# A change to a kernel

A Trainium2 kernel in raw Bass. Each change is traced through the code before it is run; then its result is given, and at the end why.

## The inputs

From the reference program:

~~~python
kernel_name = 'mk_hybrid_d2_jaxref_r8_84f127'
~~~

The reference program's inputs, by name, type and shape:

~~~text
L0_attn_a_x: float32 [2, 1024, 128]
L0_attn_a_x_r: float32 [128]
L0_attn_a_x_w: float32 [128]
L0_attn_a_x_k: float32 [128]
L0_attn_a_x_v: float32 [128]
L0_attn_a_x_a: float32 [128]
L0_attn_a_x_b: float32 [128]
L0_attn_a_x_g: float32 [128]
L0_attn_a_W_r: float32 [128, 128]
L0_attn_a_W_w: float32 [128, 128]
L0_attn_a_W_k: float32 [128, 128]
L0_attn_a_W_v: float32 [128, 128]
L0_attn_a_W_a: float32 [128, 128]
L0_attn_a_W_b: float32 [128, 128]
L0_attn_a_W_g: float32 [128, 128]
L0_attn_a_W_o: float32 [128, 128]
L0_attn_a_b_o: float32 [128]
L0_attn_a_gn_w: float32 [128]
L0_attn_a_gn_b: float32 [128]
L0_attn_b_gamma1: float32 [128]
L0_attn_b_beta1: float32 [128]
L0_attn_b_wq: float32 [128, 16, 8]
L0_attn_b_wk: float32 [128, 16, 8]
L0_attn_b_wv: float32 [128, 16, 8]
L0_attn_b_wo: float32 [16, 8, 128]
L0_attn_b_w1: float32 [128, 512]
L0_attn_b_b1: float32 [512]
L0_attn_b_w2: float32 [512, 128]
L0_attn_b_b2: float32 [128]
L0_ffn_W_router: float32 [128, 4]
L0_ffn_W1: float32 [4, 128, 512]
L0_ffn_b1: float32 [4, 512]
L0_ffn_Wo: float32 [512, 128]
L0_ffn_bo: float32 [128]
L0_ffn_ln_gamma: float32 [128]
L0_ffn_ln_beta: float32 [128]
L1_attn_a_Wq: bfloat16 [1024, 128]
L1_attn_a_bq: bfloat16 [1024]
L1_attn_a_Wk: bfloat16 [1024, 128]
L1_attn_a_bk: bfloat16 [1024]
L1_attn_a_Wv: bfloat16 [1024, 128]
L1_attn_a_bv: bfloat16 [1024]
L1_attn_a_Wo: bfloat16 [128, 1024]
L1_attn_a_bo: bfloat16 [128]
L1_attn_b_in_proj_w: float32 [128, 544]
L1_attn_b_conv_k: float32 [4, 1, 544]
L1_attn_b_conv_b: float32 [544]
L1_attn_b_theta: float32 [1, 1, 32, 8, 1]
L1_attn_b_decay_slopes: float32 [28]
L1_attn_b_anchor_slopes: float32 [4]
L1_attn_b_score_scale: float32 [32]
L1_attn_b_deriv_logits: float32 [3]
L1_attn_b_W_re: float32 [8, 8]
L1_attn_b_W_im: float32 [8, 8]
L1_attn_b_norm_scale: float32 [16]
L1_attn_b_out_proj_w: float32 [256, 128]
L1_ffn_Wq: float32 [128, 2560]
L1_ffn_Wkv: float32 [128, 5120]
L1_ffn_Ws: float32 [128, 40]
L1_ffn_Wd: float32 [128, 40]
L1_ffn_Wo: float32 [64, 640]
~~~

## The kernel

This version passes the check below. Parts that the changes do not touch are left out, as marked.

~~~python
from contextlib import ExitStack, contextmanager
import concourse.bass as bass
import numpy as np
from concourse import mybir
F32 = mybir.dt.float32
BF16 = mybir.dt.bfloat16
ALU = mybir.AluOpType
ACT = mybir.ActivationFunctionType
AX = mybir.AxisListType
P = 128
BATCH = 2
SEQ = 1024
# ... lines 13 to 30 left out
        before = self.n
# ... lines 32 to 41 left out
        sb = lambda name, shape, dt=F32: ctx.enter_context(nc.sbuf_tensor(name, shape, dt))
# ... lines 43 to 102 left out
def act_copy_transposed(core, act, dst, full, empty, turn=0):
# ... lines 104 to 106 left out
def load_stage(core):
    nc = core.nc
    with ExitStack() as ctx:
# ... lines 110 to 112 left out
        def _(sp):
            sp.dma_start(core.x[:], core.dram["x"].rearrange("b (t p) c -> p (b t) c", p=P)).then_inc(loaded, 16)
            sp.dma_start(core.ident[:], core.dram["identity"]).then_inc(loaded, 16)
            sp.wait_ge(loaded, 32)
def store_stage(core):
    nc = core.nc
    with nc.semaphore("result_out") as stored, nc.Block() as block:
        @block.sync
        def _(sp):
            sp.dma_start(core.dram["out"].rearrange("b (t p) c -> p (b t) c", p=P), core.x[:]).then_inc(stored, 16)
            sp.wait_ge(stored, 16)
def rwkv_stage(core):
# ... lines 125 to 137 left out
    with ExitStack() as ctx:
        sb = lambda name, shape, dt=F32: ctx.enter_context(nc.sbuf_tensor(tag + name, shape, dt))
# ... lines 140 to 208 left out
        def _(sp):
            for dst, src in ((weights[:], d["rw_w"].rearrange("k c n -> c k n")), (mix[:], d["rw_mix"]), (pool2[:], d["rw_pool2"]),
                             (spread2[:], d["rw_spread2"])):
                sp.dma_start(dst, src).then_inc(first_in, 16)
            for dst, src in ((give[:], d["rw_give"]), (same[:], d["rw_same"]), (eye[:], d["rw_eye"]), (pick[:], d["rw_pick"]),
                             (head[:], d["head_mask"]), (gn[:], d["rw_gn"]), (bo[:], d["rw_bo"].partition_broadcast(P))):
                sp.dma_start(dst, src).then_inc(rest_in, 16)
# ... lines 216 to 645 left out
def routed_ffn_stage(core, tag):
    nc, d = core.nc, core.dram
    E, I = 4, 512
# ... lines 649 to 652 left out
    with ExitStack() as ctx:
        sb = lambda name, shape, dt=F32: ctx.enter_context(nc.sbuf_tensor(tag + name, shape, dt))
# ... lines 655 to 684 left out
        def _(sp):
            sp.dma_start(w_router[:], d["W_router"]).then_inc(router_in, 16)
            sp.dma_start(w1[:], d["W1"].rearrange("e c i -> c e i")).then_inc(w1_in, 16)
            sp.wait_ge(b1_clear, 1)
            for part in range(PARTS):
                sp.dma_start(b1[part * GAP:part * GAP + E], d["b1"]).then_inc(b1_in, 16)
            for dst, src in ((wo[:], d["Wo"].rearrange("(j p) c -> p j c", p=P)), (bo[:], d["bo"].partition_broadcast(P)),
                             (gamma[:], d["gamma"].partition_broadcast(P)), (beta[:], d["beta"].partition_broadcast(P))):
                sp.dma_start(dst, src).then_inc(rows_in, 16)
# ... lines 694 to 892 left out
def linear_attention_stage(core):
# ... lines 894 to 900 left out
    with ExitStack() as ctx:
        sb = lambda name, shape, dt=F32: ctx.enter_context(nc.sbuf_tensor(tag + name, shape, dt))
# ... lines 903 to 941 left out
        def _(sp):
            with nc.allow_non_contiguous_dma("a scale and a bias per partition"):
                sp.dma_start(gamma[:], d["la_gamma"].unsqueeze(1)).then_inc(gamma_in, 16)
                sp.dma_start(beta[:], d["la_beta"].unsqueeze(1)).then_inc(gamma_in, 16)
            for dst, src in ((wq[:], d["la_wq"]), (wkv[:, 0:P], d["la_wk"]), (wkv[:, P:2 * P], d["la_wv"])):
                sp.dma_start(dst, src).then_inc(qkv_in, 16)
            for dst, src in ((head[:], d["head_mask"]), (wo[:], d["la_wo"]), (w1[:], d["la_w1"]),
                             (b1[:], d["la_b1"].rearrange("(j p) -> p j", p=P)),
                             (w2[:], d["la_w2"].rearrange("(j p) c -> p j c", p=P)), (b2[:], d["la_b2"].partition_broadcast(P))):
                with nc.allow_non_contiguous_dma("a bias per partition"):
                    sp.dma_start(dst, src).then_inc(rows_in, 16)
# ... lines 953 to 1251 left out
    def __init__(self, core, ctx, tag, homes, on_pool, sums, on_dve=(), deep=1):
        nc = self.nc = core.nc
        self.core = core
# ... lines 1255 to 1259 left out
        sb = lambda name, shape, dt=F32: ctx.enter_context(nc.sbuf_tensor(tag + name, shape, dt))
# ... lines 1261 to 1330 left out
        b, n = j // self.T % 2, 4 * j + 2 * h + 1
        for pool, ready in ((True, self.lo_pool), (False, self.lo_dve)):
            if any(self.on_pool[g % 4] == pool for g in (n - 1, n)):
                pe.wait_ge(ready, self.groups_on(pool, n))
        self.wait_copied(pe, n - 1)
        self.wait_copied(pe, n)
        if h == self.deep - 1 and j:
            pe.wait_ge(self.o_ready, j)
        if h == 0 and j % self.T == 0:
            pe.wait_ge(self.v_split, j // self.T + 1)
        at = (j % 2) * 130 + h * 65
        pt_hi, p_lo = self.pt_hi[:, j % self.deep], self.p_lo[:, j % self.deep]
        for k in range(self.T):
            block = slice(k * P, (k + 1) * P)
            for i, (p, v) in enumerate(((pt_hi, self.v_hi), (pt_hi, self.v_lo), (p_lo, self.v_hi))):
                ins = self.nc.tensor.matmul(self.sums[:, at:at + 65], p[:, h, block], v[:, b, k, h, :],
                                            start=(k == 0 and i == 0), stop=(k == self.T - 1 and i == 2))
        ins.then_inc(self.av_done, 1)
    def act_copy(self, act, j, h, g):
        n = 4 * j + 2 * h + g
        act.wait_ge(self.pt_full, n + 1)
        if j >= self.deep:
            act.wait_ge(self.av_done, 2 * (j - self.deep) + h + 1)
        self.nc.scalar.copy(self.pt[:, j % self.deep, h, g * CHUNK:(g + 1) * CHUNK], self.core.ps[self.home(n)]).then_inc(self.pt_copied, 1)
    def dve_copy(self, dve, j, h, g):
        n = 4 * j + 2 * h + g
        dve.wait_ge(self.pt_full, n + 1)
        if j >= self.deep:
            dve.wait_ge(self.av_done, 2 * (j - self.deep) + h + 1)
        self.nc.vector.tensor_copy(self.pt[:, j % self.deep, h, g * CHUNK:(g + 1) * CHUNK], self.core.ps[self.home(n)]).then_inc(self.pt_copied_dve, 1)
    def act_exp(self, act, j, h):
        act.wait_ge(self.max_ready, 2 * j + h + 1)
        if j >= 2:
            act.wait_ge(self.pt_full, 4 * (j - 2) + 2 * h + 2)
        self.nc.scalar.activation(self.p[:, j % 2, h, :], self.core.banks[:, 2 * h:2 * h + 2, :], ACT.Exp,
                                  bias=self.negmax[:, h:h + 1]).then_inc(self.exp_done, 1)
    def dve_max(self, dve, j, h):
        dve.wait_ge(self.s_full, 2 * j + h + 1)
        self.nc.vector.tensor_reduce(self.negmax[:, h:h + 1], self.core.banks[:, 2 * h:2 * h + 2, :], AX.XY, ALU.max,
                                     negate=True).then_inc(self.max_ready, 1)
    def dve_lo(self, dve, j, h, g):
        n, part = 4 * j + 2 * h + g, slice(g * CHUNK, (g + 1) * CHUNK)
        self.wait_copied(dve, n)
        self.nc.vector.tensor_tensor(self.p_lo[:, j % self.deep, h, part], self.core.ps[self.home(n)], self.pt_hi[:, j % self.deep, h, part],
                                     ALU.subtract).then_inc(self.lo_dve, 1)
    def pool_lo(self, pool, j, h, g):
        n, part = 4 * j + 2 * h + g, slice(g * CHUNK, (g + 1) * CHUNK)
        self.wait_copied(pool, n)
        self.nc.gpsimd.tensor_tensor(self.p_lo[:, j % self.deep, h, part], self.pt[:, j % self.deep, h, part],
                                     self.pt_hi[:, j % self.deep, h, part], ALU.subtract).then_inc(self.lo_pool, 1)
    def dve_normalise(self, dve, j, steps):
        dve.wait_ge(self.av_done, min(2 * j + 1 + self.deep, 2 * steps))
        at = (j % 2) * 130
        o = self.sums[:, at:at + 130].rearrange("p (h c) -> p h c", h=2)
        self.nc.vector.reciprocal(self.recip[:], o[:, :, 64]).then_inc(self.recip_ready, 1)
        dve.wait_ge(self.recip_ready, j + 1)
        self.nc.vector.tensor_tensor(self.o[:, j // self.T % 2, j % self.T], o[:, :, 0:64], self.core.col(self.recip[:], 64),
                                     ALU.mult).then_inc(self.o_ready, 1)
    def act_split_values(self, act, unit, ready):
        act.wait_ge(*ready)
        act.wait_ge(self.ones_ready, 1)
        self.nc.scalar.copy(self.v_hi[:, unit % 2], self.v[:]).then_inc(self.v_split_hi, 1)
    def pool_split_values(self, pool, unit):
        pool.wait_ge(self.v_split_hi, unit + 1)
        self.nc.gpsimd.tensor_tensor(self.v_lo[:, unit % 2], self.v[:], self.v_hi[:, unit % 2], ALU.subtract).then_inc(self.v_split, 1)
def attention_stage(core):
    nc, d = core.nc, core.dram
    PAIRS = 8
    UNITS = PAIRS * BATCH
    tag = "at_"
    with ExitStack() as ctx:
        sb = lambda name, shape, dt=F32: ctx.enter_context(nc.sbuf_tensor(tag + name, shape, dt))
        sem = lambda name: core.semaphore(ctx, tag + name)
        w = sb("w", [P, 3, PAIRS * P], BF16)
        bias_all, bias = sb("bias_all", [P, 2, PAIRS], BF16), sb("bias", [P, 2, PAIRS])
        bv = sb("bv", [P, PAIRS * P], BF16)
        wo_all = sb("wo_all", [P, PAIRS, P], BF16)
        wo = sb("wo", [P, PAIRS, P])
        bo = sb("bo", [P, P], BF16)
        rope = sb("rope", [P, 4, SEQ])
        xt_parts = sb("xt_parts", [P, 3, TOKENS], BF16)
        straight, crossed, swapped = (sb(n, [P, 4, CHUNK]) for n in ("straight", "crossed", "swapped"))
        o_t = sb("o_t", [P, SEQ])
        moments, stat = sb("moments", [P, TILES, 8]), sb("stat", [P, 2, TILES])
        rest = sb("rest", [P, 2, CHUNK])
        hs = HeadStream(core, ctx, tag, homes=lambda j: (4, 5, 4, 5), on_pool=((0, 0), (0, 1), (1, 0), (1, 1)), on_dve=((1, 1),), deep=2, sums=6)
        STEPS = UNITS * hs.T
        q_in, rope_in, rows_in, widened = sem("q_in"), sem("rope_in"), sem("rows_in"), sem("widened")
        var_ready, rstd_ready, normed = sem("var_ready"), sem("rstd_ready"), sem("normed")
        xt_full, hi_ready, mid_ready, rest_ready, lo_ready = (sem(n) for n in ("xt_full", "hi_ready", "mid_ready", "rest_ready", "lo_ready"))
        bias_ready, bo_added = sem("bias_ready"), sem("bo_added")
        proj_full = sem("proj_full")
        straight_ready, crossed_ready, swap_in = sem("straight_ready"), sem("crossed_ready"), [sem(f"swap_in{n}") for n in range(4)]
        q_ready, k_ready = sem("q_ready"), sem("k_ready")
        v_full, v_ready = sem("v_full"), sem("v_ready")
        ot_full, ot_ready = sem("ot_full"), sem("ot_ready")
        y_full, y_added = sem("y_full"), sem("y_added")
        dve_step = sem("dve_step")
        spare = core.ps[7]
        chunk_of = lambda c: slice(c * CHUNK, (c + 1) * CHUNK)
        tiles_of = lambda c: range(4 * c, 4 * c + 4)
        block = core.block(ctx)
# ... lines 1433 to 1438 stand in the diff
                             (bo[:], d["at_bo"].partition_broadcast(P))):
                sp.dma_start(dst, src).then_inc(rows_in, 16)
            for n in range(4 * UNITS):
                sp.wait_ge(crossed_ready, n + 1)
                if n >= 4:
                    sp.wait_ge(q_ready if n % 4 < 2 else k_ready, n // 4 * 2 - 1 + n % 2)
                for i in range(4):
                    sp.dma_start(swapped[32 * i:32 * i + 32, n % 4], crossed[32 * (i ^ 1):32 * (i ^ 1) + 32, n % 4]).then_inc(swap_in[n % 4], 16)
        @block.tensor
        def _(pe):
            def turn_tokens(c):
                pe.wait_ge(normed, c + 1)
                for t in range(4):
                    ins = nc.tensor.transpose(core.ps[4 + c][:, t * P:(t + 1) * P], core.xn[:, 4 * c + t, :], core.ident[:])
                ins.then_inc(xt_full, 1)
            def project(unit, n, out):
                pair, b = unit // BATCH, unit % BATCH
                if n < 4:
                    at = b * SEQ + n % 2 * CHUNK
                    for i in range(3):
                        ins = nc.tensor.matmul(out, w[:, n // 2, pair * P:(pair + 1) * P], xt_parts[:, i, at:at + CHUNK],
                                               start=(i == 0), stop=(i == 2))
                    ins.then_inc(proj_full, 1)
                else:
                    for t in range(4):
                        at = b * SEQ + (4 * (n - 4) + t) * P
                        for i in range(3):
                            ins = nc.tensor.matmul(out[:, t * P:(t + 1) * P], xt_parts[:, i, at:at + P],
                                                   w[:, 2, pair * P:(pair + 1) * P], start=(i == 0), stop=(i == 2))
                    ins.then_inc(v_full, 1)
            def project_beside(unit, n):
                if n == 0:
                    if unit == 1:
                        pe.wait_ge(lo_ready, CHUNKS)
                    else:
                        pe.wait_ge(v_ready, unit * 2)
                    if unit >= 3:
                        pe.wait_ge(y_added, (unit - 2) * 2)
                elif n <= 4:
                    pe.wait_ge(straight_ready, unit * 4 + n)
                else:
                    pe.wait_ge(v_ready, unit * 2 + 1)
                project(unit, n, spare)
            def output(unit, n):
                pair, b = unit // BATCH, unit % BATCH
                if n == 0:
                    pe.wait_ge(v_ready, 2 * min(unit + 3, UNITS))
                    if unit:
                        pe.wait_ge(y_added, unit * 2)
                    pe.wait_ge(hs.o_ready, (unit + 1) * hs.T)
                else:
                    pe.wait_ge(ot_ready, unit * 2 + min(n, 2))
                if n == 3:
                    pe.wait_ge(y_added, unit * 2 + 1)
                for t in range(4):
                    tile = 4 * (n % 2) + t
                    if n < 2:
                        ins = nc.tensor.transpose(spare[:, t * P:(t + 1) * P], hs.o[:, b, tile].rearrange("p h c -> p (h c)"),
                                                  core.ident[:])
                    else:
                        ins = nc.tensor.matmul(spare[:, t * P:(t + 1) * P], o_t[:, tile * P:(tile + 1) * P], wo[:, pair, :],
                                               start=True, stop=True)
                ins.then_inc(ot_full if n < 2 else y_full, 1)
            def beside(unit, t, second):
                if t < 4 and not second or t == 4:
                    if unit + 1 < UNITS:
                        project_beside(unit + 1, t + second)
                elif unit and (t in (5, 6) and not second or t == 7):
                    if unit == 1 and t == 5:
                        pe.wait_ge(widened, 1)
# ... lines 1509 to 1515 stand in the diff
            for n in range(4, 6):
                project(0, n, core.ps[n])
            turn_tokens(2)
            turn_tokens(3)
            pe.wait_ge(q_ready, 2)
            pe.wait_ge(k_ready, 2)
            hs.scores(pe, 0)
            for i in range(2):
                hs.transpose(pe, 0, 0, i, STEPS)
            for j in range(STEPS):
                unit, t = j // hs.T, j % hs.T
                if j + 1 < STEPS:
                    if t == hs.T - 1:
                        pe.wait_ge(q_ready, (unit + 2) * 2)
                        pe.wait_ge(k_ready, (unit + 2) * 2)
                    hs.scores(pe, j + 1)
                for i in range(2):
                    hs.transpose(pe, j, 1, i, STEPS)
                if j:
                    hs.values(pe, j - 1, 1)
                hs.values(pe, j, 0)
                beside(unit, t, 0)
                if j + 1 < STEPS:
                    for i in range(2):
                        hs.transpose(pe, j + 1, 0, i, STEPS)
                beside(unit, t, 1)
            hs.values(pe, STEPS - 1, 1)
            for n in range(4):
                output(UNITS - 1, n)
        @block.scalar
        def _(act):
            def root(c):
                act_tile_rstd(core, act, stat, tiles_of(c), var_ready, rstd_ready, c + 1)
            def high_part(c):
                act.wait_ge(xt_full, c + 1)
                nc.scalar.copy(xt_parts[:, 0, chunk_of(c)], core.ps[4 + c]).then_inc(hi_ready, 1)
            def middle_part(c):
                act.wait_ge(rest_ready, c + 1)
                nc.scalar.copy(xt_parts[:, 1, chunk_of(c)], rest[:, c % 2]).then_inc(mid_ready, 1)
            root(0)
            root(1)
            high_part(0)
            high_part(1)
            root(2)
            middle_part(0)
            middle_part(1)
            root(3)
            for c in range(2, 4):
                high_part(c)
            for c in range(2, 4):
                middle_part(c)
            def copy_outputs(unit, n):
                act.wait_ge(ot_full, unit * 2 + n + 1)
                nc.scalar.copy(o_t[:, n * CHUNK:(n + 1) * CHUNK], spare).then_inc(ot_ready, 1)
            for h in range(2):
                hs.act_exp(act, 0, h)
            hs.act_split_values(act, 0, (v_ready, 2))
            for i in range(2):
                hs.act_copy(act, 0, 0, i)
            for j in range(STEPS):
                unit, t = j // hs.T, j % hs.T
                hs.act_copy(act, j, 1, 0)
                if j + 1 < STEPS:
                    for h in range(2):
                        hs.act_exp(act, j + 1, h)
                    for i in range(2):
                        hs.act_copy(act, j + 1, 0, i)
                if t in (5, 6) and unit:
                    copy_outputs(unit - 1, t - 5)
                if t == 5 and unit + 1 < UNITS:
                    hs.act_split_values(act, unit + 1, (v_ready, (unit + 2) * 2))
            for n in range(2):
                copy_outputs(UNITS - 1, n)
        @block.gpsimd
        def _(pool):
            g = nc.gpsimd
            hs.fill(pool)
            pool.wait_ge(rows_in, 3 * 16)
            g.tensor_copy(wo[:], wo_all[:]).then_inc(widened, 1)
            def sum_halves(unit, n):
                pool.wait_ge(straight_ready, unit * 4 + n + 1)
                pool.wait_ge(swap_in[n], 64 * (unit + 1))
                g.tensor_tensor((hs.q if n < 2 else hs.kt)[:, unit % 2, chunk_of(n % 2)], straight[:, n], swapped[:, n],
                                ALU.add).then_inc(q_ready if n < 2 else k_ready, 1)
            for n in range(4):
                sum_halves(0, n)
            hs.pool_split_values(pool, 0)
            pool.wait_ge(normed, CHUNKS)
            g.tensor_tensor(core.x[:], core.x[:], core.row(bo[:]), ALU.add).then_inc(bo_added, 1)
            for j in range(STEPS):
                unit, t = j // hs.T, j % hs.T
                for i in range(2):
                    hs.pool_lo(pool, j, 0, i)
                hs.pool_lo(pool, j, 1, 0)
                if unit + 1 < UNITS:
                    if t in (2, 3, 4, 5):
                        sum_halves(unit + 1, t - 2)
                    if t == 6:
                        hs.pool_split_values(pool, unit + 1)
                hs.pool_lo(pool, j, 1, 1)
        @block.vector
        def _(dve):
            v = nc.vector
            step = Chain(dve, dve_step)
            def moments_of(c):
                tile_moments(core, step, core.x, moments, stat, tiles_of(c), 1e-5, var_ready)
            def normalise(c):
                dve.wait_ge(rstd_ready, c + 1)
                for t in tiles_of(c):
                    ins = v.tensor_scalar(core.xn[:, t, :], core.x[:, t, :], moments[:, t, 0:1], stat[:, 1, t:t + 1], ALU.subtract, ALU.mult)
                ins.then_inc(normed, 1)
            def rest_of(c):
                dve.wait_ge(hi_ready, c + 1)
                if c >= 2:
                    dve.wait_ge(mid_ready, c - 1)
                v.tensor_tensor(rest[:, c % 2], core.ps[4 + c], xt_parts[:, 0, chunk_of(c)], ALU.subtract).then_inc(rest_ready, 1)
            def low_part(c):
                dve.wait_ge(mid_ready, c + 1)
                v.tensor_tensor(xt_parts[:, 2, chunk_of(c)], rest[:, c % 2], xt_parts[:, 1, chunk_of(c)], ALU.subtract).then_inc(lo_ready, 1)
            def rotate(unit, n, src):
                pair = unit // BATCH
                dve.wait_ge(proj_full, unit * 4 + n + 1)
                if unit:
                    dve.wait_ge(q_ready if n < 2 else k_ready, unit * 2 - 1 + n % 2)
                    dve.wait_ge(swap_in[n], 64 * unit)
                v.scalar_tensor_tensor(out=crossed[:, n], in0=src, scalar=bias[:, n // 2, pair:pair + 1],
                                       in1=rope[:, 2 * (n // 2) + 1, chunk_of(n % 2)], op0=ALU.add, op1=ALU.mult).then_inc(crossed_ready, 1)
                v.scalar_tensor_tensor(out=straight[:, n], in0=src, scalar=bias[:, n // 2, pair:pair + 1],
                                       in1=rope[:, 2 * (n // 2), chunk_of(n % 2)], op0=ALU.add, op1=ALU.mult).then_inc(straight_ready, 1)
            def place_values(unit, n, src):
                pair = unit // BATCH
                if n == 0 and unit:
                    dve.wait_ge(hs.v_split, unit)
                dve.wait_ge(v_full, unit * 2 + n + 1)
                v.tensor_tensor(hs.v[:, 4 * n:4 * n + 4, :, 0:64], src.rearrange("p (t h c) -> p t h c", t=4, h=2),
                                bv[:, pair * P:(pair + 1) * P].rearrange("p (h c) -> p h c", h=2).unsqueeze(1).to_broadcast([P, 4, 2, 64]),
                                ALU.add).then_inc(v_ready, 1)
            def add_outputs(unit, n):
                dve.wait_ge(y_full, unit * 2 + n + 1)
                at = unit % BATCH * hs.T + 4 * n
                if unit >= BATCH:
                    dve.wait_ge(y_added, (unit - 1) * 2)
                else:
                    dve.wait_ge(bo_added, 1)
                v.tensor_tensor(core.x[:, at:at + 4, :], core.x[:, at:at + 4, :], spare.rearrange("p (t c) -> p t c", c=P),
                                ALU.add).then_inc(y_added, 1)
            moments_of(0)
            moments_of(1)
            normalise(0)
            normalise(1)
            dve.wait_ge(q_in, 2 * 16)
            v.tensor_copy(bias[:], bias_all[:]).then_inc(bias_ready, 1)
            moments_of(2)
            rest_of(0)
            rest_of(1)
            low_part(0)
            low_part(1)
            moments_of(3)
            normalise(2)
            normalise(3)
            dve.wait_ge(rope_in, 16)
            dve.wait_ge(bias_ready, 1)
            for n in range(4):
                rotate(0, n, core.ps[n])
            dve.wait_ge(rows_in, 3 * 16)
            for n in range(2):
                place_values(0, n, core.ps[4 + n])
            rest_of(2)
            rest_of(3)
            for h in range(2):
                hs.dve_max(dve, 0, h)
            low_part(2)
            low_part(3)
            for j in range(STEPS):
                unit, t = j // hs.T, j % hs.T
                if j + 1 < STEPS:
                    for h in range(2):
                        hs.dve_max(dve, j + 1, h)
                hs.dve_copy(dve, j, 1, 1)
                if j:
                    hs.dve_normalise(dve, j - 1, STEPS)
                if t < 4 and unit + 1 < UNITS:
                    rotate(unit + 1, t, spare)
                if t == 4 and unit + 1 < UNITS:
                    for n in range(2):
                        place_values(unit + 1, n, spare)
                if t == 7 and unit:
                    for n in range(2):
                        add_outputs(unit - 1, n)
            hs.dve_normalise(dve, STEPS - 1, STEPS)
            for n in range(2):
                add_outputs(UNITS - 1, n)
def expert_attention_stage(core, tag):
    nc, d = core.nc, core.dram
    H, E, D, TOP = 8, 5, 64, 3
    PAIRS = H // 2
    UNITS = PAIRS * BATCH
    ED = E * D
    ROWS_OUT = (P, P, ED - 2 * P)
    T = SEQ // P
    TOTAL = UNITS * T
    LEAD = T + 3
    EARLY = 6 * T + 4 * (LEAD - T)
    DVE_SUMS = (2, 4, 7)
    with ExitStack() as ctx:
        sb = lambda name, shape, dt=F32: ctx.enter_context(nc.sbuf_tensor(tag + name, shape, dt))
        sem = lambda name: core.semaphore(ctx, tag + name)
        w = sb("w", [P, 3 * H, ED])
        w_gate = sb("w_gate", [P, 2 * H * E])
        wo = sb("wo", [P, 3, P])
        moments, stat = sb("moments", [P, TILES, 8]), sb("stat", [P, 2, TILES])
        gate = sb("gate", [P, PAIRS, 2, 2 * TILES, E])
        mask = sb("mask", [P, PAIRS, 2, 2 * TILES, E])
        beats = [sb(f"beats{e}", [P, 6 * 2 * TILES, E - 1 - e]) for e in range(E - 1)]
        lost = sb("lost", [P, 6 * 2 * TILES, E - 1])
        scratch = sb("scratch", [P, 6 * 2 * ED])
        qk_product = scratch[:, 0:4 * 2 * ED].rearrange("p (t k h e c) -> p t k h e c", t=2, k=2, h=2, e=E)
        v_product = scratch[:, 4 * 2 * ED:6 * 2 * ED].rearrange("p (t h e c) -> p t h e c", t=2, h=2, e=E)
        tok = sb("tok", [P, 2, T, 2, D])
        routed = sb("routed", [P, 2, E, D])
        z = sb("z", [P, TILES, ED])
        z_t = sb("z_t", [P, 3, P])
        hs = HeadStream(core, ctx, tag, homes=lambda j: (4, 4, 0, 1) if j < TOTAL - T else (4, 6, 4, 6),
                        on_pool=((0, 0), (1, 1)), sums=5)
        STEPS = UNITS * T
        gate_in, first_in, rest_in = sem("gate_in"), sem("first_in"), sem("rest_in")
        var_ready, rstd_ready, normed = sem("var_ready"), sem("rstd_ready"), sem("normed")
        xt_full, xt_copied = sem("xt_full"), sem("xt_copied")
        gates_full, gates_ready, counts_clear = sem("gates_full"), sem("gates_ready"), sem("counts_clear")
        mask_ready, gates_applied = sem("mask_ready"), sem("gates_applied")
        proj_full = sem("proj_full")
        product_ready = sem("product_ready")
        tok_ready, tok_early, v_early = sem("tok_ready"), sem("tok_early"), sem("v_early")
        v_ready = sem("v_ready")
# ... lines 1750 to 1796 left out
        def _(sp):
            sp.dma_start(w_gate[:], d["ex_gate"]).then_inc(gate_in, 16)
            sp.dma_start(w[:].rearrange("p (k h) n -> p k h n", k=3)[:, :, 0:2],
                         d["ex_w"].rearrange("k c (h n) -> c k h n", n=ED)[:, :, 0:2]).then_inc(first_in, 16)
            for dst, src in ((w[:].rearrange("p (k h) n -> p k h n", k=3)[:, :, 2:H],
# ... lines 1802 to 1804 left out
                sp.dma_start(dst, src).then_inc(rest_in, 16)
# ... lines 1806 to 2167 left out
def ssm_stage(core):
# ... lines 2169 to 2178 left out
    with ExitStack() as ctx:
        sb = lambda name, shape, dt=F32: ctx.enter_context(nc.sbuf_tensor(tag + name, shape, dt))
# ... lines 2181 to 2231 left out
        def _(sp):
            sp.dma_start(w_in[:], d["ss_in"]).then_inc(w_loaded, 16)
            taps_all = d["ss_taps"].partition_broadcast(P)
            with nc.allow_non_contiguous_dma("taps of some channels"):
                sp.dma_start(taps[:, :, 0:P], taps_all[:, :, 0:P]).then_inc(first_taps, 16)
                sp.dma_start(taps[:, :, P:SCORES + K], taps_all[:, :, P:SCORES + K]).then_inc(other_taps, 16)
# ... lines 2238 to 2245 left out
            for dst, src in pairs:
                with nc.allow_non_contiguous_dma("small constants"):
                    sp.dma_start(dst, src).then_inc(loads, 16)
# ... lines 2249 to 2677 left out
        core = Core(nc, dram, ctx)
# ... lines 2679 to 2769 left out
~~~

## The check

Each version is built for the chip and then run in the instruction-level simulator with its race detector on. The run must end, and the outputs must be finite and agree with the reference within bounds. A version can fail by a data race, a semaphore race, a deadlock, NaN or inf, wrong values, a read of memory that it has not written, or a refusal by the build. The simulator fills memory that was never written with NaN and refuses most reads of bytes that still belong to an earlier tile.

## Change 1, to the kernel above

~~~diff
--- before.py
+++ after.py
@@ -1433,6 +1433,8 @@
         @block.sync
         def _(sp):
             sp.dma_start(w[:], d["at_w"].rearrange("k c n -> c k n")).then_inc(q_in, 16)
+            sp.wait_ge(q_in, 16)
+            sp.dma_start(xt_parts[:, 0, 0:128], w[:, 0, 0:128], transpose=True).then_inc(q_in, 16)
             sp.dma_start(bias_all[:], d["at_bias"]).then_inc(q_in, 16)
             sp.dma_start(rope[:], d["rope"].rearrange("k p s -> p k s")).then_inc(rope_in, 16)
             for dst, src in ((bv[:], d["at_bv"].partition_broadcast(P)), (wo_all[:], d["at_wo"].rearrange("(g p) c -> p g c", p=P)),
@@ -1509,7 +1511,7 @@
                     output(unit - 1, t - 5 + second)
             turn_tokens(0)
             turn_tokens(1)
-            pe.wait_ge(q_in, 2 * 16)
+            pe.wait_ge(q_in, 3 * 16)
             for n in range(4):
                 pe.wait_ge(lo_ready, n % 2 + 1)
                 project(0, n, core.ps[n])
~~~

### Trace

1. The diff, hunk by hunk.
   - Sync queue: after the `w` load come `sp.wait_ge(q_in, 16)` and a transposing DMA from `w[:, 0, 0:128]` to `xt_parts[:, 0, 0:128]`, which adds 16 to `q_in`. The `bias_all` load follows as before.
   - Tensor queue: `pe.wait_ge(q_in, 2 * 16)` becomes `3 * 16`.
   - No tile, bank or name is added. The vector queue's `dve.wait_ge(q_in, 2 * 16)` is not in the diff.

2. Is the new DMA legal? `w` and `xt_parts` are both `BF16`, so elements are 2 bytes. The block is 128 partitions by 128 columns, the destination is SBUF, and the issuer is sync. The Trainium skill's DMA page asks for a hardware descriptor queue, 2-byte data, partitions in a multiple of 16, an SBUF destination and 32-byte alignment. The slice starts at column 0 of its row; the base address is not printed. No other transposing DMA appears in the printed lines of this stage. Nothing printed calls for a refusal.

3. Is the source written? `w` is filled by the first DMA, which adds 16. At `sp.wait_ge(q_in, 16)` only that DMA has been issued on `q_in`, so 16 means all of `w` landed. This read closes.

4. Values of `q_in`, by hand: `w` takes it from 0 to 16, and sync passes its wait. Then the transpose (+16) and the `bias_all` load (+16) are issued back to back with no wait between them. The final value is 48.
   The tensor queue's 48 is the total, so it can be met only when all three have landed. That wait closes, and no wait here exceeds 48, so no deadlock follows from the count.

5. What does the vector queue's 32 mean now? The lines are `dve.wait_ge(q_in, 2 * 16)` and then `v.tensor_copy(bias[:], bias_all[:])`. Before the change, 32 was the total of `w` and `bias_all`. Now 16 from `w` is certain, and the other 16 can come from the transpose, from `bias_all`, or from a mixture of their per-engine increments.
   Could queue order make 32 mean something definite? The same page says that completion is not FIFO per issuing engine, and that two DMAs in flight sharing one semaphore can let a wait pass before either has fully landed. So 32 can be met by different increments. Even if the transpose always came first, 32 would then say nothing of `bias_all`, whose load would still be in flight when `bias` is copied. The suspicion stands: the wait is ambiguous, and the read after it is unordered with its producer.

6. Who else writes `xt_parts[:, 0, 0:128]`? `high_part(0)` on the scalar queue: `act.wait_ge(xt_full, 1)`, then a copy into `xt_parts[:, 0, chunk_of(0)]`, which covers those 128 columns.
   `xt_full` comes from `turn_tokens(0)`, which waits on `normed` 1. That comes from `normalise(0)`, which waits on `rstd_ready`. None of these waits on `q_in`. The tensor queue's wait for 48 stands after `turn_tokens(1)`, too late to hold back `high_part(0)`.
   So the scalar write and the DMA write are unordered: a second fault, a write-write data race. `rest_of(0)` on the vector queue also reads those columns. It sits after the wait for 32, which does not prove that the transpose has landed.

7. Would values be wrong if no detector spoke? If the transpose lands before the scalar copy, the copy overwrites all 128 columns and the result is right. If it lands later, piece 0 of the first token tile holds weights. That is possible, depending on timing.

8. Which fault is met first? The transpose and the `bias_all` load are in flight together soon after `w` lands, so the mixed increments on `q_in` come early.
   `normalise(0)` and `normalise(1)` are consecutive on the vector queue, and the wait for 32 comes right after them. In the same span the tensor queue has four transposes to finish before `high_part(0)` can write. The vector wait is thus probably reached about when, or before, the scalar copy starts. The order is close, and the part of `root(1)` in it is not printed.

9. Remaining places. `rope_in` and `rows_in` keep their own counts (16 and 48). The `swap_in` semaphores are untouched. The tensor queue's reads of `w` and `xt_parts` come after 48 and the `lo_ready` waits.

10. Weighing. A pass would need 32 on `q_in` to identify the `bias_all` load, and step 5 shows that it does not. Two faults stand: the wait for 32 that either of two concurrent DMAs can meet, and the unordered writes of `xt_parts`. The first is set up as soon as both DMAs are issued and holds on every schedule. The forecast is a semaphore race, with a data race on `xt_parts` or `bias_all` the close alternative.

Verdict before the run: it fails with a semaphore race (chance of passing: 3 in 100).

### Result

The version failed with a data race.

~~~text
RaceCondition: Single-core race (core 0)
WRITE(at_xt_parts) without proper synchronization with prior op WRITE(at_xt_parts) that updates at_q_in to 32, but this WRITE only waited on at_q_in >= 0. The prior op is SDMA packets on HWDGE queue of SP (qSPDynamicHW) engines 0,1,2,3,4,5,6,7,8,9,10,11,12,13,14,15 (#43 on engine 0).
Prior Instruction I-5738 :  SP DmaTransposeAnt wait:S[at_q_in]>=16 out=[dt.bfloat16@at_xt_parts_set:[[6144, 128], [1, 128]]] in=[dt.bfloat16@at_w_set:[[3072, 128], [1, 128]]] tile_src_rows=16 tile_src_cols=128  update:S[at_q_in]+=16
Current Instruction I-18001 : ACT TensorCopy wait:S[at_xt_full]>=1 out=[dt.bfloat16@at_xt_parts_set:[[6144, 128], [1, 512]]] in=[dt.float32@banks_set+2048:[[4096, 128], [1, 512]]]  update:S[at_hi_ready]++1
  Fi
~~~

## Trying a fix

Step 6 found this: I-5738 is the transpose that takes `at_q_in` to 32, and I-18001 is `high_part(0)`, waiting only on `at_xt_full` 1 and on `at_q_in` 0. The text is cut at "Fi". The scalar queue needs the full 48, and so does step 5's vector wait.

~~~diff
--- before.py
+++ after.py
@@ -1557,4 +1557,5 @@
             root(0)
             root(1)
+            act.wait_ge(q_in, 3 * 16)
             high_part(0)
             high_part(1)
@@ -1666,5 +1667,5 @@
             normalise(0)
             normalise(1)
-            dve.wait_ge(q_in, 2 * 16)
+            dve.wait_ge(q_in, 3 * 16)
             v.tensor_copy(bias[:], bias_all[:]).then_inc(bias_ready, 1)
             moments_of(2)
~~~

The total on `q_in` is 48, so both new waits prove that `w`, the transpose and `bias_all` have landed. The scalar copy then overwrites the transposed block in order, and `bias` is copied from complete data. Sync issues all three DMAs after waiting only on the first, so no cycle appears. Later readers of piece 0 follow `hi_ready` or `lo_ready`. The remaining risk is a fault of the transpose that this race hid. Chance of passing: 91 in 100.

The patched version passed the check.

The run confirms that both waits together pass the check; the patched version was not run on a chip. The patch cures the race on `xt_parts`. One sentence of the try is loose: sync issues the `w` load before its wait, and only the transpose and the `bias_all` load after it. The vector hunk, which mends step 5's fault, was not tested alone. `high_part(0)` now also waits for the `bias_all` load, which it does not need, because 48 is the only count on the shared `q_in` that proves that the transpose has landed. The transpose stays where the change put it, and the copy overwrites its block.

## Why change 1 failed

The deciding rule is the Trainium skill's DMA page: the completion semaphore is the ordering an author has. Before the change no DMA wrote these columns in this stage's printed lines, so the copy needed no wait on `q_in`.

A chip would be exposed too. If the DMA lands after `rest_of(0)` has read the high part, the three parts no longer sum to the tokens. How often it lands that late was not measured.

The trace in hindsight. Step 6 found the reported pair; the error is the ranking in steps 8 and 10. Step 8 guessed from timing whether the vector wait or the scalar copy came first, and step 10 credited only the semaphore fault with holding "on every schedule". The missing order on `xt_parts` holds on every schedule as well, because `high_part(0)` had no path to `q_in`. The body of `act_tile_rstd` is left out, but the message's `at_q_in >= 0` confirms this.

Step 7 is true of piece 0 but does not follow it into the sum of the three parts. A landing after the copy but wholly before `rest_of(0)` reads is largely repaired, because the rest is `core.ps[4 + c]` minus whatever `xt_parts[:, 0, ...]` holds. Only a landing during or after that read leaves the sum wrong.

The second fault, `dve.wait_ge(q_in, 2 * 16)` with the transpose and the `bias_all` load both in flight, is supported by the skill page, though the message does not report it.

To carry over. When an added DMA writes bytes that an engine also reads or writes, follow that engine's waits back to the DMA's semaphore, and the waits before the DMA back to the engine. If neither path orders the two accesses, rank the data race at least level with a miscounted wait on the same semaphore.
